# A change to a kernel

A Trainium2 kernel in raw Bass. Each change is traced through the code before it is run; then its result is given, and at the end why.

## The inputs

The reference program's inputs, by name, type and shape:

~~~text
x: float32 [128, 512]
src: int32 [4096]
dst: int32 [4096]
edge_attr_4: float32 [4096, 4]
edge_attr_8: float32 [4096, 8]
L0_gnn_ln1_w: float32 [512]
L0_gnn_ln1_b: float32 [512]
L0_gnn_w_in: float32 [1536, 512]
L0_gnn_b_in: float32 [1536]
L0_gnn_w_out: float32 [512, 512]
L0_gnn_b_out: float32 [512]
L0_gnn_ln2_w: float32 [512]
L0_gnn_ln2_b: float32 [512]
L0_gnn_w1: float32 [2048, 512]
L0_gnn_b1: float32 [2048]
L0_gnn_w2: float32 [512, 2048]
L0_gnn_b2: float32 [512]
L1_gnn_W_up0: float32 [128, 128]
L1_gnn_W_up1: float32 [128, 128]
L1_gnn_W_mlp1: float32 [8, 64]
L1_gnn_W_mlp2: float32 [64, 64]
L1_gnn_W_mlp3: float32 [64, 64]
L1_gnn_W_mlp4: float32 [64, 512]
L1_gnn_W_out0: float32 [256, 128]
L1_gnn_W_out1: float32 [256, 128]
L2_gnn_W1: float32 [512, 1024]
L2_gnn_b1: float32 [1024]
L2_gnn_W2: float32 [1024, 512]
L2_gnn_b2: float32 [512]
L2_gnn_eps: float32 [1]
L3_gnn_W1: float32 [512, 64]
L3_gnn_b1: float32 [64]
L3_gnn_W2: float32 [64, 512]
L3_gnn_b2: float32 [512]
~~~

## The kernel

This version passes the check below. Parts that the changes do not touch are left out, as marked.

~~~python
import concourse.bass as bass
from concourse import mybir
from contextlib import ExitStack
N = 128
D = 512
DB = D // 128
E = 4096
EC = E // 128
SB = 4
SBC = EC // SB
HALF = 512
H = 8
DH = D // H
F0 = 4 * D
F0B = F0 // 128
F2 = 2 * D
F2B = F2 // 128
F3 = 64
MUL = 128
RB = 8
HID = 64
EPS = 1e-5
NEG = -1e9
SILU_2MOM = 1.679177
AVG_NEIGH = 10.0
T_COUNTS, T_SOFT, T_ATTN, T_PROJ, T_NORM2, T_MLP, T_NORM3, T_LIFT = 4, 8, 9, 11, 19, 21, 26, 28
POOL_OH = 10
WARM = 11
UNROLL = 4
PATH_SCALE = SILU_2MOM * HID ** -0.5
LAG = 3
C_BQK, C_BV, C_LN1W, C_LN1B, C_LN2W, C_LN2B = 0, 8, 12, 16, 20, 24
C_B1, C_L2B1, C_EPS, C_Y = 28, 44, 52, 53
C_ALL = C_Y + 4 * EC
def gnn_stack(nc, x_d, cols_d, idx_d, srow_d, feat_d, wm1_d, wm23_d, w4_d, brow_d, b31_d,
              wqk_d, wv_d, wout_d, w1_d, w2_d, wup_d, wo_d, l2w1_d, l2w2_d, l3w1_d, l3w2_d, out_d):
    f32, bf16, f32r, i32 = mybir.dt.float32, mybir.dt.bfloat16, mybir.dt.float32r, mybir.dt.int32
    ALU, ACT, AX = mybir.AluOpType, mybir.ActivationFunctionType, mybir.AxisListType
    ctx = ExitStack()
    with ctx:
        base = (nc.sbuf_base + 63) // 64 * 64
        size = {f32: 4, f32r: 4, i32: 4, bf16: 2}
        def at(name, offset, shape, dt):
            return nc.alloc_sbuf_tensor_at(name, shape, dt, offset=offset)
        cursor = [base]
        def sb(name, shape, dt):
            n = size[dt]
            for s in shape[1:]:
                n *= s
            t = at(name, cursor[0], shape, dt)
            cursor[0] += (n + 63) // 64 * 64
            return t
        o_wqk = cursor[0]
        wqk = sb("wqk", [128, DB, 2 * D], f32)
        l2w1 = at("l2w1", o_wqk, [128, DB, F2], f32)
        o_wv = cursor[0]
        wv = sb("wv", [128, DB, D], f32)
        wout = sb("wout", [128, DB, D], f32)
        oh = at("oh", o_wv, [128, EC, 128], f32r)
        o_w1 = cursor[0]
        w1 = sb("w1", [128, 4, DB, 512], f32)
        o_w2 = cursor[0]
        w2 = sb("w2", [128, F0B, D], f32)
        wup = sb("wup", [128, 2, MUL], f32)
        wo = sb("wo", [128, 4, MUL], f32)
        wm1 = sb("wm1", [2 * RB, 128], f32)
        wm23 = sb("wm23", [128, 2, 128], f32)
        o_w4 = cursor[0]
        w4 = sb("w4", [128, 4 * MUL], f32)
        gsel = [at(f"gsel{i}", o_w4 + i * 512, [128, 128], f32r) for i in range(UNROLL)]
        w4hi = sb("w4hi", [128, 4 * MUL], f32r)
        w4lo = sb("w4lo", [128, 4 * MUL], f32r)
        l3w1 = sb("l3w1", [128, DB, F3], f32)
        l3w2 = sb("l3w2", [F3 + 1, D], f32)
        o_tpw = cursor[0]
        tpw = sb("tpw", [128, EC, 4 * MUL], f32)
        chunk_bytes = 4 * MUL * 4
        stk = [at(f"stk{s}", o_tpw + (26 + 2 * s) * chunk_bytes, [128, 2, HALF], f32r) for s in range(3)]
        stk.append(sb("stk3", [128, 2, HALF], f32r))
        qkT = at("qkT", o_tpw + 20 * chunk_bytes, [128, 8, 128], f32)
        prob = at("prob", o_tpw + 22 * chunk_bytes, [128, H, 128], f32)
        probT = at("probT", o_tpw + 24 * chunk_bytes, [128, H, 128], f32)
        l2w2 = at("l2w2", o_tpw, [128, F2B, D], f32)
        assert F2B == 8
        msg = at("msg", o_tpw + 8 * chunk_bytes, [128, 8, 128], f32)
        msgT = at("msgT", o_tpw + 10 * chunk_bytes, [128, 8, 128], f32)
        hid2T = at("hid2T", o_tpw + 12 * chunk_bytes, [128, F2B, 128], f32)
        hid0T = at("hid0T", o_wqk, [128, F0B, 128], f32)
        feat = at("feat", o_w1, [2 * RB, SB, HALF], f32)
        hid = [at(f"hid{i}", o_w1 + (i + 1) * 4 * SB * HALF, [128, SB, HALF], f32) for i in range(2)]
        ohs = at("ohs", o_w2, [128, EC, 128], bf16)
        ohd = at("ohd", o_w2 + EC * 256, [128, EC, 128], bf16)
        o = o_w1
        ysel = [at(f"ysel{i}", o + i * 1536, [128, 3, 128], f32) for i in range(UNROLL)]
        o += UNROLL * 1536
        tdot = [at(f"tdot{i}", o + i * 512, [128, 128], f32) for i in range(UNROLL)]
        o += UNROLL * 512
        src_i = at("src_i", o, [128, E], i32)
        assert o + 4 * E <= o_w2
        xup_hi = at("xup_hi", o_w2, [128, D], f32r)
        xup_lo = at("xup_lo", o_w2 + 2048, [128, D], f32r)
        o = o_w2 + 4096
        prod = [at(f"prod{i}", o + i * 3072, [128, 6, 128], f32) for i in range(UNROLL)]
        o += UNROLL * 3072
        ac_hi = [at(f"ac_hi{i}", o + i * 2048, [128, 512], f32r) for i in range(UNROLL)]
        o += UNROLL * 2048
        ac_lo = [at(f"ac_lo{i}", o + i * 2048, [128, 512], f32r) for i in range(UNROLL)]
        o += UNROLL * 2048
        assert o <= o_w2 + 4 * F0B * D
        warm = sb("warm", [128, D], bf16)
        cols = sb("cols", [128, C_ALL], f32)
        idx_i = sb("idx_i", [128, 2, EC], i32)
        end_f = sb("end_f", [128, 2, EC], f32)
        brow = sb("brow", [128, 3, D], f32)
        b31 = sb("b31", [128, F3], f32)
        ident = sb("ident", [128, 128], f32)
        iota_row = sb("iota_row", [128, 128], f32)
        iota_rb = sb("iota_rb", [128, 128], bf16)
        iota_p = sb("iota_p", [128, 1], f32)
        neghalf = sb("neghalf", [128, 1], f32)
        nscale = sb("nscale", [128, 1], f32)
# ... lines 122 to 128 left out
        hn = sb("hn", [128, D], f32)
        zn = sb("zn", [128, D], f32)
        xr = sb("xr", [128, D], f32)
        un = sb("un", [128, D], f32)
        hT = sb("hT", [128, DB, 128], f32)
        y0s = sb("y0s", [128, EC], f32)
        stats = sb("stats", [128, 6], f32)
        mv = sb("mv", [128, 2], f32)
        ve = sb("ve", [128, 1], f32)
        rstd = sb("rstd", [128, 1], f32)
        vn = sb("vn", [128, D], f32)
        smax = sb("smax", [128, H], f32)
        ssum = sb("ssum", [128, H], f32)
        srec = sb("srec", [128, H], f32)
        oT = sb("oT", [128, DB, 128], f32)
        r3 = sb("r3", [128, F3 + 1], f32)
        zT = sb("zT", [F3 + 1, 128], f32)
        assert cursor[0] <= nc.sbuf_usable_end, (cursor[0], nc.sbuf_usable_end)
        P = [ctx.enter_context(nc.psum_tensor(f"bank{i}", [128, 512], f32)) for i in range(8)]
        def sem(name):
            return ctx.enter_context(nc.semaphore(name))
        in_x, in_cols, in_idx, in_srow, in_feat, in_wm = (sem(f"in_{n}") for n in ("x", "cols", "idx", "srow", "feat", "wm"))
        in_w4, in_brow, in_wqk, in_wv, in_wout = (sem(f"in_{n}") for n in ("w4", "brow", "wqk", "wv", "wout"))
        in_small = sem("in_small")
        in_w1 = [sem(f"in_w1_{j}") for j in range(4)]
        in_w2 = [sem(f"in_w2_{j}") for j in range(4)]
        in_l2w1, in_l2w2, out_sent = sem("in_l2w1"), sem("in_l2w2"), sem("out_sent")
        consts_ready, iota_cast, zeroed, idx_cast = (
            sem(n) for n in ("consts_ready", "iota_cast", "zeroed", "idx_cast"))
        warm_ready = sem("warm_ready")
        var_ready, rstd_ready, dve_chain = sem("var_ready"), sem("rstd_ready"), sem("dve_chain")
        h_ready, hT_ready, hT_act, hT_dve = sem("h_ready"), sem("hT_ready"), sem("hT_act"), sem("hT_dve")
        rad_mm, rad_act, split_ready, w4_split = sem("rad_mm"), sem("rad_act"), sem("split_ready"), sem("w4_split")
        hi_ready, tpw_mm, tpw_act, tpw_dve = sem("hi_ready"), sem("tpw_mm"), sem("tpw_act"), sem("tpw_dve")
        onehots_pool = sem("onehots_pool")
        onehots, counts_mm, counts_ready = sem("onehots"), sem("counts_mm"), sem("counts_ready")
        qk_mm, v_mm, qk_ready, v_ready = sem("qk_mm"), sem("v_mm"), sem("qk_ready"), sem("v_ready")
        scores_mm, max_ready, exp_ready, prob_ready = sem("scores_mm"), sem("max_ready"), sem("exp_ready"), sem("prob_ready")
        probT_mm, probT_act, probT_dve = sem("probT_mm"), sem("probT_act"), sem("probT_dve")
        o_mm, o_ready, proj_mm, hb_ready, xr_ready = (
            sem("o_mm"), sem("o_ready"), sem("proj_mm"), sem("hb_ready"), sem("xr_ready"))
        up_mm, up_act, up_dve, down_mm, res_ready = sem("up_mm"), sem("up_act"), sem("up_dve"), sem("down_mm"), sem("res_ready")
        lift_mm, lift_hi, lift_ready = sem("lift_mm"), sem("lift_hi"), sem("lift_ready")
        gsel_ready, oh_ready, ysel_ready = sem("gsel_ready"), sem("oh_ready"), sem("ysel_ready")
        y0s_ready, y0_in = sem("y0s_ready"), sem("y0_in")
        t0_ready, ac_ready, ac_rounded, ac_left = sem("t0_ready"), sem("ac_ready"), sem("ac_rounded"), sem("ac_left")
        gathered, t_steps, prod_ready, scattered = sem("gathered"), sem("t_steps"), sem("prod_ready"), sem("scattered")
        msg_dve, msg_act, msgT_mm, msgT_dve, msgT_act = (
            sem("msg_dve"), sem("msg_act"), sem("msgT_mm"), sem("msgT_dve"), sem("msgT_act"))
        l1_mm, l1_done = sem("l1_mm"), sem("l1_done")
        rst_mm, rst_ready, up2_mm, up2_act, up2_dve, down2_mm, hb2_ready = (
            sem(n) for n in ("rst_mm", "rst_ready", "up2_mm", "up2_act", "up2_dve", "down2_mm", "hb2_ready"))
        r3_mm, r3_ready, z3_mm, z3_ready, out_mm, out_ready = (
            sem(n) for n in ("r3_mm", "r3_ready", "z3_mm", "z3_ready", "out_mm", "out_ready"))
        by_dve = (1, 2, 26, 27)
        def taken(c):
            n = sum(1 for k in by_dve if k <= c)
            return (tpw_dve, n) if c in by_dve else (tpw_act, c + 1 - n)
        def path_views(c):
            return (tpw[:, c, :].rearrange("p (q u) -> p q u", q=4), P[4 + c % 4][:, :].rearrange("p (q u) -> p q u", q=4))
        def y_of(c, m):
            return cols[:, bass.ds(C_Y + 4 * c + m, 1)]
        block = ctx.enter_context(nc.Block())
        @block.sync
        def _(sp):
            sp.dma_start(xs[:, :], x_d).then_inc(in_x, 16)
            sp.dma_start(idx_i[:, :, :], idx_d).then_inc(in_idx, 16)
            sp.dma_start(cols[:, :], cols_d).then_inc(in_cols, 16)
            sp.dma_start(w4[:, :], w4_d).then_inc(in_w4, 16)
            sp.dma_start(wqk[:, :, :], wqk_d).then_inc(in_wqk, 16)
            sp.dma_start(wv[:, :, :], wv_d).then_inc(in_wv, 16)
            sp.dma_start(brow[:, :, :], brow_d.partition_broadcast(128)).then_inc(in_brow, 16)
            sp.dma_start(wout[:, :, :], wout_d).then_inc(in_wout, 16)
            sp.dma_start(wup[:, :, :], wup_d).then_inc(in_small, 16)
            sp.dma_start(wo[:, :, :], wo_d).then_inc(in_small, 16)
            sp.dma_start(l3w1[:, :, :], l3w1_d).then_inc(in_small, 16)
            sp.dma_start(l3w2[:, :], l3w2_d).then_inc(in_small, 16)
            sp.dma_start(b31[:, :], b31_d.partition_broadcast(128)).then_inc(in_small, 16)
            sp.wait_ge(rad_mm, 12)
            sp.wait_ge(split_ready, 2 * SB)
            for j in range(4):
                sp.dma_start(w1[:, j, :, :], w1_d[:, j, :, :]).then_inc(in_w1[j], 16)
            sp.wait_ge(counts_mm, 2)
            for j in range(4):
                sp.dma_start(w2[:, 4 * j:4 * j + 4, :], w2_d[:, 4 * j:4 * j + 4, :]).then_inc(in_w2[j], 16)
            sp.wait_ge(up_mm, F0B)
            sp.dma_start(src_i[:, :], srow_d.partition_broadcast(128)).then_inc(in_srow, 16)
            sp.wait_ge(down_mm, 1)
            sp.dma_start(l2w1[:, :, :], l2w1_d).then_inc(in_l2w1, 16)
            sp.wait_ge(prod_ready, F2B)
            sp.dma_start(l2w2[:, :, :], l2w2_d).then_inc(in_l2w2, 16)
            for g in range(2):
                half = slice(g * 256, g * 256 + 256)
                sp.wait_ge(out_ready, g + 1)
                sp.dma_start(out_d[:, half], un[:, half]).then_inc(out_sent, 16)
            sp.wait_ge(out_sent, 32)
        @block.gpsimd
        def _(pool):
            pool.memset(neghalf[:, :], -0.5).then_inc(consts_ready, 1)
            pool.iota(iota_row[:, :], pattern=[[1, 128]], base=0, channel_multiplier=0,
                      allow_small_or_imprecise_dtypes=True).then_inc(consts_ready, 1)
            pool.iota(iota_p[:, :], pattern=[[1, 1]], base=0, channel_multiplier=1,
                      allow_small_or_imprecise_dtypes=True).then_inc(consts_ready, 1)
            pool.memset(ident[:, :], 0.0).then_inc(zeroed, 1)
            pool.wait_ge(zeroed, 1)
            pool.affine_select(out=ident[:, :], in_=ident[:, :], compare_op=ALU.not_equal, fill=1.0,
                               base=0, pattern=[[-1, 128]], channel_multiplier=1).then_inc(consts_ready, 1)
            def root(n):
                pool.wait_ge(var_ready, n)
                pool.tensor_tensor(rstd[:, :], ve[:, :], neghalf[:, :], ALU.pow).then_inc(rstd_ready, 1)
            pool.wait_ge(consts_ready, 4)
            root(1)
            root(2)
            pool.wait_ge(idx_cast, 1)
            for c in range(EC - POOL_OH, EC):
                pool.tensor_scalar(ohd[:, c, :], iota_row[:, :], end_f[:, 1, c:c + 1], None,
                                   ALU.is_equal).then_inc(onehots_pool, 1)
            pool.wait_ge(h_ready, 1)
            pool.wait_ge(in_brow, 16)
            pool.tensor_tensor(un[:, :], hn[:, :], brow[:, 0, :], ALU.add).then_inc(hb_ready, 1)
            pool.tensor_tensor(xs[:, :], xs[:, :], brow[:, 1, :], ALU.add).then_inc(hb_ready, 1)
            root(3)
            pool.wait_ge(xr_ready, 1)
            pool.wait_ge(hb_ready, 2)
            pool.tensor_tensor(xs[:, :], xs[:, :], xr[:, :], ALU.add).then_inc(hb_ready, 1)
            pool.wait_ge(proj_mm, 1)
            for c in range(EC):
                pool.tensor_scalar(oh[:, c, :], iota_row[:, :], end_f[:, 1, c:c + 1], None,
                                   ALU.is_equal).then_inc(oh_ready, 1)
            root(4)
            pool.wait_ge(in_srow, 16)
            pool.wait_ge(w4_split, 1)
            def select(c):
                if c >= UNROLL:
                    pool.wait_ge(gathered, c - UNROLL + 1)
                pool.tensor_scalar(gsel[c % UNROLL][:, :], src_i[:, c * 128:(c + 1) * 128], iota_p[:, :], None,
                                   ALU.is_equal).then_inc(gsel_ready, 1)
            for c in range(UNROLL):
                select(c)
            for c in range(EC):
                b = c % UNROLL
                pool.wait_ge(ac_rounded, c + 1)
                pool.tensor_tensor(ac_lo[b][:, :], prod[b][:, 1:5, :].rearrange("p q u -> p (q u)"), ac_hi[b][:, :],
                                   ALU.subtract).then_inc(ac_left, 1)
                if c + UNROLL < EC:
                    select(c + UNROLL)
            root(5)
            pool.wait_ge(h_ready, 5)
            pool.tensor_tensor(xs[:, :], xs[:, :], brow[:, 2, :], ALU.add).then_inc(hb2_ready, 1)
            pool.wait_ge(rstd_ready, 5)
            pool.tensor_scalar(un[:, :], hn[:, :], rstd[:, :], None, ALU.mult).then_inc(hb2_ready, 1)
            pool.wait_ge(hb2_ready, 2)
            pool.tensor_tensor(xs[:, :], xs[:, :], un[:, :], ALU.add).then_inc(hb2_ready, 1)
            root(6)
        @block.scalar
        def _(act):
            act.dma_start(feat[:, :, :], feat_d).then_inc(in_feat, 16)
            act.dma_start(wm1[:, :], wm1_d).then_inc(in_wm, 16)
            act.dma_start(wm23[:, :, :], wm23_d).then_inc(in_wm, 16)
            act.preload_act_table(ACT.Silu)
            def radial(layer):
                for s in range(SB):
                    act.wait_ge(rad_mm, SB * layer + s + 1)
                    scale = RB ** -0.5 if layer == 0 else SILU_2MOM * HID ** -0.5
                    act.activation(hid[layer % 2][:, s, :], P[4 + s][:, :], ACT.Silu,
                                   scale=scale).then_inc(rad_act, 1)
            def tpw_out(cs):
                for c in cs:
                    if c not in by_dve:
                        act.wait_ge(tpw_mm, c + 1)
                        act.activation(tpw[:, c, :], P[4 + c % 4][:, :], ACT.Copy,
                                       scale=PATH_SCALE).then_inc(tpw_act, 1)
            def xn_out(w, b):
                for j in (2, 3):
                    act.activation(hT[:, j, :], P[1][:, (j - 2) * 128:(j - 1) * 128], ACT.Identity,
                                   scale=cols[:, w + j:w + j + 1],
                                   bias=cols[:, b + j:b + j + 1]).then_inc(hT_act, 1)
            radial(0)
            act.wait_ge(in_cols, 16)
            act.wait_ge(hT_ready, 1)
            xn_out(C_LN1W, C_LN1B)
# ... lines 310 to 319 left out
            for g in range(2):
                act.wait_ge(max_ready, g + 1)
                for b in range(4):
                    s = 4 * g + b
                    act.activation(prob[:, s, :], prob[:, s, :], ACT.Exp, bias=smax[:, s:s + 1],
                                   accum_out=ssum[:, s:s + 1]).then_inc(exp_ready, 1)
            tpw_out(range(1, T_SOFT))
            act.wait_ge(probT_mm, 2)
            act.activation(probT[:, 4:8, :], P[1][:, :], ACT.Copy).then_inc(probT_act, 1)
            tpw_out(range(T_SOFT, T_NORM2))
            act.wait_ge(hT_ready, 2)
            xn_out(C_LN2W, C_LN2B)
            tpw_out(range(T_NORM2, T_MLP))
            for j in range(1, F0B, 2):
                act.wait_ge(up_mm, j + 1)
                act.activation(hid0T[:, j, :], P[j % 3][:, 0:128], ACT.Relu,
                               bias=cols[:, C_B1 + j:C_B1 + j + 1]).then_inc(up_act, 1)
            tpw_out(range(T_MLP, T_NORM3))
            act.wait_ge(hT_ready, 3)
            act.activation(hT[:, 2:4, :], P[1][:, 0:256], ACT.Copy).then_inc(hT_act, 1)
            tpw_out(range(T_NORM3, EC))
            def weigh(c, k, first):
                act.wait_ge(gathered, c + 1)
                act.activation(tdot[k][:, :], P[k][:, 128:256], ACT.Copy, scale=y_of(c, 1)).then_inc(t0_ready, 1)
                if not first:
                    act.wait_ge(scattered, c - UNROLL + 1)
                one = oh[:, bass.ds(c, 1), :].rearrange("p a n -> p (a n)").bitcast(f32)
                for m in range(3):
                    last = act.activation(ysel[k][:, m, :], one, ACT.Copy, scale=y_of(c, m + 1))
                last.then_inc(ysel_ready, 1)
            def rounded(c, k):
                act.wait_ge(ac_ready, c + 1)
                act.activation(ac_hi[k][:, :], prod[k][:, 1:5, :].rearrange("p q u -> p (q u)"),
                               ACT.Copy).then_inc(ac_rounded, 1)
            act.wait_ge(oh_ready, EC)
            for k in range(UNROLL):
                weigh(k, k, True)
                if k >= 1:
                    rounded(k - 1, k - 1)
            with act.Fori(1, EC // UNROLL) as i:
                for k in range(UNROLL):
                    weigh(i * UNROLL + k, k, False)
                    rounded(i * UNROLL + (k - 1), (k - 1) % UNROLL)
            rounded(EC - 1, UNROLL - 1)
            act.wait_ge(scattered, EC)
            act.activation(msg[:, 4:7, :], P[7][:, 0:384], ACT.Copy).then_inc(msg_act, 1)
            act.activation(msg[:, 7, :], P[7][:, 384:512], ACT.Copy, scale=3.0 ** -0.5).then_inc(msg_act, 1)
            act.wait_ge(msgT_mm, 2)
            act.activation(msgT[:, 4:8, :], P[1][:, :], ACT.Copy).then_inc(msgT_act, 1)
            for j in range(1, F2B, 2):
                act.wait_ge(up2_mm, j + 1)
                act.activation(hid2T[:, j, :], P[(1, 2, 4, 5)[j % 4]][:, 0:128], ACT.Relu,
                               bias=cols[:, C_L2B1 + j:C_L2B1 + j + 1]).then_inc(up2_act, 1)
            act.wait_ge(hT_ready, 4)
            act.activation(hT[:, 2:4, :], P[1][:, 0:256], ACT.Copy).then_inc(hT_act, 1)
        @block.vector
        def _(dve):
            chained = [0]
            def link(ins):
                chained[0] += 1
                ins.then_inc(dve_chain, 1)
                dve.wait_ge(dve_chain, chained[0])
            def stat(src):
                link(dve.bn_stats(stats[:, :], src))
                link(dve.bn_aggr(mv[:, :], stats[:, :]))
                dve.tensor_scalar(ve[:, :], mv[:, 1:2], EPS, None, ALU.add).then_inc(var_ready, 1)
            def relu_norm(n):
                stat(xs[:, :])
                link(dve.tensor_scalar(hn[:, :], xs[:, :], mv[:, 0:1], 0.0, ALU.subtract, ALU.max))
                dve.wait_ge(rstd_ready, n)
                ins = dve.tensor_scalar(hn[:, :], hn[:, :], rstd[:, :], None, ALU.mult)
                ins.then_inc(h_ready, 1)
            def relu_center():
                stat(xs[:, :])
                dve.tensor_scalar(hn[:, :], xs[:, :], mv[:, 0:1], 0.0, ALU.subtract, ALU.max).then_inc(h_ready, 1)
            def affine_norm(src, n):
                stat(src)
                dve.wait_ge(rstd_ready, n)
                dve.tensor_scalar(zn[:, :], src, mv[:, 0:1], rstd[:, :], ALU.subtract, ALU.mult)\
                   .then_inc(h_ready, 1)
            def tpw_out(cs):
                for c in cs:
                    if c not in by_dve:
                        continue
                    dve.wait_ge(tpw_mm, c + 1)
                    if c < T_MLP:
                        dve.tensor_scalar(tpw[:, c, :], P[4 + c % 4][:, :], PATH_SCALE, None,
                                          ALU.mult).then_inc(tpw_dve, 1)
                    else:
                        w, q = path_views(c)
                        dve.tensor_scalar(w[:, 1:3, :], q[:, 1:3, :], y0s[:, c:c + 1], None, ALU.mult)
                        dve.tensor_scalar(w[:, 0:4:3, :], q[:, 0:4:3, :], PATH_SCALE, None, ALU.mult).then_inc(tpw_dve, 1)
            def times_y0(c):
                dve.wait_ge(*taken(c))
                dve.tensor_scalar(tpw[:, c, 128:384], tpw[:, c, 128:384], cols[:, C_Y + 4 * c:C_Y + 4 * c + 1], None,
                                  ALU.mult).then_inc(y0_in, 1)
            dve.memset(warm[:, :], 0.0).then_inc(warm_ready, 1)
            dve.wait_ge(in_x, 16)
            relu_norm(1)
            dve.wait_ge(h_ready, 1)
            affine_norm(hn[:, :], 2)
            dve.wait_ge(consts_ready, 4)
            link(dve.tensor_copy(iota_rb[:, :], iota_row[:, :]))
            dve.wait_ge(in_idx, 16)
            dve.tensor_copy(end_f[:, :, :], idx_i[:, :, :]).then_inc(idx_cast, 1)
            dve.wait_ge(idx_cast, 1)
            def onehot(k, t, cs):
                for c in cs:
                    dve.tensor_scalar(t[:, c, :], iota_rb[:, :], end_f[:, k, c:c + 1], None,
                                      ALU.is_equal).then_inc(onehots, 1)
            onehot(0, ohs, range(12))
            dve.wait_ge(in_cols, 16)
            dve.wait_ge(hT_ready, 1)
            for j in (0, 1):
                dve.tensor_scalar(hT[:, j, :], P[0][:, j * 128:(j + 1) * 128],
                                  cols[:, C_LN1W + j:C_LN1W + j + 1], cols[:, C_LN1B + j:C_LN1B + j + 1],
                                  ALU.mult, ALU.add).then_inc(hT_dve, 1)
            dve.tensor_scalar(y0s[:, :], cols[:, C_Y:C_Y + 4 * EC:4], PATH_SCALE, None, ALU.mult).then_inc(y0s_ready, 1)
            dve.wait_ge(in_w4, 16)
            link(dve.tensor_copy(w4hi[:, :], w4[:, :]))
            dve.tensor_tensor(w4lo[:, :], w4[:, :], w4hi[:, :], ALU.subtract).then_inc(w4_split, 1)
            onehot(0, ohs, range(12, EC))
            onehot(1, ohd, range(EC - POOL_OH))
# ... lines 443 to 450 left out
            for g in range(2):
                dve.wait_ge(qk_mm, g + 1)
                dve.tensor_tensor(qkT[:, 4 * g:4 * g + 4, :],
                                  P[2 + g][:, :].rearrange("p (b n) -> p b n", b=4),
                                  cols[:, C_BQK + 4 * g:C_BQK + 4 * g + 4].unsqueeze(2).broadcast_to([128, 4, 128]),
                                  ALU.add).then_inc(qk_ready, 1)
            dve.wait_ge(counts_mm, 1)
            link(dve.tensor_tensor(adj[:, :], P[1][:, 0:128], ident[:, :], ALU.add))
            dve.tensor_scalar(eps1[:, :], cols[:, C_EPS:C_EPS + 1], 1.0, None, ALU.add).then_inc(dve_chain, 1)
            link(dve.tensor_scalar(mask[:, :], adj[:, :], 0.5, NEG, ALU.is_lt, ALU.mult))
            chained[0] += 1
# ... lines 462 to 464 left out
            for g in range(2):
# ... lines 466 to 471 left out
                link(dve.tensor_reduce(smax[:, 4 * g:4 * g + 4], prob[:, 4 * g:4 * g + 4, :], AX.X, ALU.max))
                dve.tensor_scalar(smax[:, 4 * g:4 * g + 4], smax[:, 4 * g:4 * g + 4], -1.0, None,
                                  ALU.mult).then_inc(max_ready, 1)
            tpw_out(range(0, T_SOFT))
            dve.wait_ge(counts_mm, 2)
            dve.tensor_tensor(cnt_ds[:, :], P[0][:, 0:128], ident[:, :], ALU.add).then_inc(counts_ready, 1)
            for g in range(2):
                dve.wait_ge(exp_ready, 4 * g + 4)
                link(dve.reciprocal(srec[:, 4 * g:4 * g + 4], ssum[:, 4 * g:4 * g + 4]))
                for b in range(4):
                    s = 4 * g + b
                    dve.tensor_scalar(prob[:, s, :], prob[:, s, :], srec[:, s:s + 1], None,
                                      ALU.mult).then_inc(prob_ready, 1)
            dve.wait_ge(probT_mm, 1)
# ... lines 486 to 521 left out
            dve.scalar_tensor_tensor(out=xup_lo[:, :], in0=P[2][:, :], scalar=nscale[:, :], in1=xup_hi[:, :],
                                     op0=ALU.mult, op1=ALU.subtract).then_inc(lift_ready, 1)
            def messages(c, k, first):
                g, p, t = P[k], prod[k], tdot[k]
                w = tpw[:, bass.ds(c, 1), :].rearrange("p a (q u) -> p (a q) u", q=4)
# ... lines 527 to 566 left out
            dve.wait_ge(rstd_ready, 5)
            dve.tensor_scalar(cnt_n[:, :], cnt_sd[:, :], rstd[:, :], None, ALU.mult).then_inc(h_ready, 1)
            dve.wait_ge(rst_mm, 1)
            dve.tensor_copy(hT[:, :, :], P[0][:, :].rearrange("p (b n) -> p b n", b=4)).then_inc(rst_ready, 1)
# ... lines 571 to 584 left out
            link(dve.scalar_tensor_tensor(out=r3[:, 0:F3], in0=P[2][:, 0:F3], scalar=rstd[:, :], in1=b31[:, :],
                                          op0=ALU.mult, op1=ALU.add))
            dve.tensor_scalar(r3[:, 0:F3], r3[:, 0:F3], 0.0, None, ALU.max).then_inc(r3_ready, 1)
            dve.wait_ge(z3_mm, 1)
            dve.tensor_copy(zT[:, :], P[4][0:F3 + 1, 0:128]).then_inc(z3_ready, 1)
# ... lines 590 to 594 left out
        def _(pe):
            def transposes(src, n, dsts, signal):
                for j in range(n):
                    last = pe.transpose(dsts[j], src[j], ident[:, :])
                last.then_inc(signal, 1)
            def radial(layer):
                for s in range(SB):
                    if layer == 0:
                        pe.matmul(P[4 + s][:, :], wm1[:, :], feat[:, s, :], start=True, stop=True).then_inc(rad_mm, 1)
                    else:
                        pe.wait_ge(rad_act, SB * (layer - 1) + s + 1)
                        pe.matmul(P[4 + s][:, :], wm23[:, layer - 1, :], hid[(layer - 1) % 2][:, s, :],
                                  start=True, stop=True).then_inc(rad_mm, 1)
            def paths(cs):
                for c in cs:
                    s, half, col = c // SBC, c % SBC // 4, c % 4 * 128
                    if c >= 4:
                        pe.wait_ge(*taken(c - 4))
                    h = stk[s][:, half, col:col + 128]
                    pe.matmul(P[4 + c % 4][:, :], h, w4hi[:, :], start=True, stop=False)
                    pe.matmul(P[4 + c % 4][:, :], h, w4lo[:, :], start=False, stop=True).then_inc(tpw_mm, 1)
            def counts(bank, a, b):
                for c in range(EC):
                    last = pe.matmul(bank[:, 0:128], a[:, c, :], b[:, c, :], start=c == 0, stop=c == EC - 1)
                last.then_inc(counts_mm, 1)
            def blocks(src):
                return [src[:, j * 128:(j + 1) * 128] for j in range(4)]
            two_banks = [P[j // 2][:, (j % 2) * 128:(j % 2 + 1) * 128] for j in range(4)]
            pe.wait_ge(warm_ready, 1)
            for _ in range(WARM):
                pe.matmul(P[0][:, :], warm[:, 0:128], warm[:, :], start=True, stop=True)
            pe.wait_ge(in_feat, 16)
            pe.wait_ge(in_wm, 32)
            radial(0)
            pe.wait_ge(consts_ready, 4)
# ... lines 630 to 636 left out
            for b in range(8):
                for j in range(DB):
                    last = pe.matmul(P[2 + b // 4][:, b % 4 * 128:(b % 4 + 1) * 128], wqk[:, j, b * 128:(b + 1) * 128],
                                     hT[:, j, :], start=j == 0, stop=j == DB - 1)
                if b % 4 == 3:
                    last.then_inc(qk_mm, 1)
            pe.wait_ge(in_wv, 16)
            for j in range(DB):
                last = pe.matmul(P[0][:, :], hT[:, j, :], wv[:, j, :], start=j == 0, stop=j == DB - 1)
            last.then_inc(v_mm, 1)
            pe.wait_ge(onehots, 2 * EC - POOL_OH)
# ... lines 648 to 650 left out
            for g in range(2):
                rows = slice(64 * g, 64 * g + 64)
                for b in range(4):
                    last = pe.matmul(P[2 + g][:, b * 128:(b + 1) * 128], qkT[rows, b, :], qkT[rows, 4 + b, :],
                                     start=True, stop=True)
                last.then_inc(scores_mm, 1)
            pe.wait_ge(w4_split, 1)
            pe.wait_ge(split_ready, 2 * SB)
            paths(range(0, T_COUNTS))
# ... lines 660 to 669 left out
            for g in range(2):
# ... lines 671 to 674 left out
                for b in range(4):
                    h = 2 * b + g
                    last = pe.matmul(P[2][64 * g:64 * g + 64, b * 128:(b + 1) * 128], vn[:, h * DH:(h + 1) * DH],
                                     probT[:, 4 * g + b, :], start=True, stop=True)
            last.then_inc(o_mm, 1)
            paths(range(T_ATTN, T_PROJ))
            pe.wait_ge(o_ready, 1)
            pe.wait_ge(in_wout, 16)
            for j in range(DB):
                last = pe.matmul(P[3][:, :], oT[:, j, :], wout[:, j, :], start=j == 0, stop=j == DB - 1)
            last.then_inc(proj_mm, 1)
            paths(range(T_PROJ, T_NORM2))
# ... lines 687 to 691 left out
            def down(j):
                if j % 4 == 0:
                    pe.wait_ge(in_w2[j // 4], 16)
                if j % 2:
                    pe.wait_ge(up_act, j // 2 + 1)
                else:
                    pe.wait_ge(up_dve, j // 2 + 1)
                return pe.matmul(P[3][:, :], hid0T[:, j, :], w2[:, j, :], start=j == 0, stop=j == F0B - 1)
            for f in range(F0B):
                if f % 4 == 0:
                    pe.wait_ge(in_w1[f // 4], 16)
                for j in range(DB):
                    last = pe.matmul(P[f % 3][:, 0:128], w1[:, f // 4, j, f % 4 * 128:(f % 4 + 1) * 128],
                                     hT[:, j, :], start=j == 0, stop=j == DB - 1, skip_group_check=True)
                last.then_inc(up_mm, 1)
                if f >= 2:
                    down(f - 2)
            down(F0B - 2)
            down(F0B - 1).then_inc(down_mm, 1)
            paths(range(T_MLP, T_NORM3))
            pe.wait_ge(in_small, 80)
            pe.wait_ge(h_ready, 4)
            views = [hn[:, 0:128]] + [hn[:, 128 + m:512:3] for m in range(3)]
            transposes(views, 4, two_banks, hT_ready)
            paths(range(T_NORM3, T_LIFT))
            pe.wait_ge(hT_act, 5)
            pe.wait_ge(hT_dve, 5)
            for j in range(4):
                last = pe.matmul(P[2][:, j * 128:(j + 1) * 128], hT[:, j, :], wup[:, min(j, 1), :], start=True, stop=True)
            last.then_inc(lift_mm, 1)
            paths(range(T_LIFT, EC))
            pe.wait_ge(lift_ready, 1)
            def gather(c, k, first):
                pe.wait_ge(gsel_ready, c + 1)
                if not first:
                    pe.wait_ge(prod_ready, c - UNROLL + 1)
                pe.matmul(P[k][:, :], gsel[k][:, :], xup_hi[:, :], start=True, stop=False)
                pe.matmul(P[k][:, :], gsel[k][:, :], xup_lo[:, :], start=False, stop=True).then_inc(gathered, 1)
            def scatter(c, k):
                p, first, last = prod[k], c == 0, c == EC - 1
                pe.wait_ge(ysel_ready, c + 1)
                pe.wait_ge(prod_ready, c + 1)
                for m in range(3):
                    pe.matmul(P[7][:, m * 128:(m + 1) * 128], ysel[k][:, m, :], p[:, 0, :],
                              start=first and m == 0, stop=last, skip_group_check=True)
                pe.matmul(P[7][:, 384:512], oh[:, c, :].bitcast(f32), p[:, 5, :], start=False, stop=last,
                          skip_group_check=True)
                pe.wait_ge(ac_rounded, c + 1)
                pe.matmul(P[6][:, :], oh[:, c, :], ac_hi[k][:, :], start=first, stop=False,
                          skip_group_check=True)
                pe.wait_ge(ac_left, c + 1)
                pe.matmul(P[6][:, :], oh[:, c, :], ac_lo[k][:, :], start=False, stop=last,
                          skip_group_check=True).then_inc(scattered, 1)
            pe.wait_ge(oh_ready, EC)
            for c in range(EC + LAG):
                if c == LAG:
                    pe.wait_ge(*taken(EC - 2))
                    pe.wait_ge(*taken(EC - 1))
                if c < EC:
# ... lines 751 to 763 left out
            for n, (j, ja) in enumerate(((0, 7), (4, 1), (5, 2), (6, 3))):
                g = 0 if n == 0 else 2
                pe.matmul(P[4][:, n * 128:(n + 1) * 128], msgT[:, j, :], wo[:, g, :], start=True, stop=False)
                last = pe.matmul(P[4][:, n * 128:(n + 1) * 128], msgT[:, ja, :], wo[:, g + 1, :], start=False, stop=True)
            last.then_inc(l1_mm, 1)
            pe.wait_ge(h_ready, 6)
            for j in range(DB):
                last = pe.matmul(P[0][:, j * 128:(j + 1) * 128], hn[:, j * 128:(j + 1) * 128], cnt_n[:, :],
                                 start=True, stop=True)
            last.then_inc(rst_mm, 1)
            pe.wait_ge(rst_ready, 1)
# ... lines 775 to 777 left out
            def down2(j):
                if j % 2:
                    pe.wait_ge(up2_act, j // 2 + 1)
                else:
                    pe.wait_ge(up2_dve, j // 2 + 1)
                return pe.matmul(P[3][:, :], hid2T[:, j, :], l2w2[:, j, :], start=j == 0, stop=j == F2B - 1)
            for f in range(F2B):
                for j in range(DB):
                    last = pe.matmul(P[(1, 2, 4, 5)[f % 4]][:, 0:128], l2w1[:, j, f * 128:(f + 1) * 128], hT[:, j, :],
                                     start=j == 0, stop=j == DB - 1, skip_group_check=True)
                last.then_inc(up2_mm, 1)
                if f >= 2:
# ... lines 790 to 795 left out
            pe.wait_ge(hT_act, 6)
            for j in range(DB):
                last = pe.matmul(P[2][:, 0:F3], hT[:, j, :], l3w1[:, j, :], start=j == 0, stop=j == DB - 1)
            last.then_inc(r3_mm, 1)
            pe.wait_ge(r3_ready, 2)
            pe.matmul(P[4][0:F3 + 1, 0:128], r3[:, :], cnt_ds[:, :], start=True, stop=True).then_inc(z3_mm, 1)
            pe.wait_ge(z3_ready, 1)
            for g in range(2):
                pe.matmul(P[5 + g][:, 0:256], zT[:, :], l3w2[:, g * 256:g * 256 + 256],
                          start=True, stop=True).then_inc(out_mm, 1)
def kernel(**inputs):
    import numpy as np
# ... lines 808 to 811 left out
    def per_partition(v):
        return v.reshape(-1, 128).T
    def k_major(w):
        return w.reshape(-1, 128, w.shape[1]).transpose(1, 0, 2)
    def twice(w):
        r, c = w.shape
        t = np.zeros((2 * r, 2 * c), w.dtype)
        t[:r, :c] = w
        t[r:, c:] = w
        return t
# ... lines 822 to 824 left out
    y = a['edge_attr_4'].reshape(EC, 128, 4).transpose(1, 0, 2).reshape(128, 4 * EC)
    w2b = np.concatenate([a['L3_gnn_W2'], a['L3_gnn_b2'][None]], 0)
    arrays = {
        'x': a['x'],
        'cols': np.concatenate([per_partition(b_in[:2 * D]), per_partition(b_in[2 * D:]),
                                per_partition(a['L0_gnn_ln1_w']), per_partition(a['L0_gnn_ln1_b']),
                                per_partition(a['L0_gnn_ln2_w']), per_partition(a['L0_gnn_ln2_b']),
                                per_partition(a['L0_gnn_b1']), per_partition(a['L2_gnn_b1']),
                                np.broadcast_to(a['L2_gnn_eps'], (128, 1)), y], 1),
        'idx': np.stack([src.reshape(EC, 128).T, dst.reshape(EC, 128).T], 1),
        'srow': src,
        'feat': a['edge_attr_8'].reshape(SB, 2, HALF, RB).transpose(1, 3, 0, 2).reshape(2 * RB, SB, HALF),
        'wm1': twice(a['L1_gnn_W_mlp1']),
        'wm23': np.stack([twice(a['L1_gnn_W_mlp2']), twice(a['L1_gnn_W_mlp3'])], 1),
# ... lines 839 to 843 left out
        'wout': k_major(a['L0_gnn_w_out'].T),
        'w1': k_major(a['L0_gnn_w1'].T).reshape(128, DB, 4, 512).transpose(0, 2, 1, 3),
        'w2': k_major(a['L0_gnn_w2'].T),
        'wup': np.stack([a['L1_gnn_W_up0'], a['L1_gnn_W_up1']], 1),
# ... lines 848 to 855 left out
    args = [nc.dram_tensor(k, v.shape, _mybir.dt.from_np(v.dtype), kind="ExternalInput").ap() for k, v in arrays.items()]
    out = nc.dram_tensor("out", (N, D), _mybir.dt.float32, kind="ExternalOutput").ap()
# ... lines 858 to 861 left out
~~~

## The check

Each version is built for the chip and then run in the instruction-level simulator with its race detector on. The run must end, and the outputs must be finite and agree with the reference within bounds. A version can fail by a data race, a semaphore race, a deadlock, NaN or inf, wrong values, a read of memory that it has not written, or a refusal by the build. The simulator fills memory that was never written with NaN and refuses most reads of bytes that still belong to an earlier tile.

## Change 1, to the kernel above

~~~diff
--- before.py
+++ after.py
@@ -65,9 +65,7 @@
         wo = sb("wo", [128, 4, MUL], f32)
         wm1 = sb("wm1", [2 * RB, 128], f32)
         wm23 = sb("wm23", [128, 2, 128], f32)
-        o_w4 = cursor[0]
         w4 = sb("w4", [128, 4 * MUL], f32)
-        gsel = [at(f"gsel{i}", o_w4 + i * 512, [128, 128], f32r) for i in range(UNROLL)]
         w4hi = sb("w4hi", [128, 4 * MUL], f32r)
         w4lo = sb("w4lo", [128, 4 * MUL], f32r)
         l3w1 = sb("l3w1", [128, DB, F3], f32)
@@ -86,17 +84,20 @@
         msgT = at("msgT", o_tpw + 10 * chunk_bytes, [128, 8, 128], f32)
         hid2T = at("hid2T", o_tpw + 12 * chunk_bytes, [128, F2B, 128], f32)
         hid0T = at("hid0T", o_wqk, [128, F0B, 128], f32)
+        assert 4 * 128 * (F0B + EC // 2) <= 4 * DB * 2 * D
+        o_src = (o_wqk + 4 * 128 * F0B, o_w1)
+        src_i = [at(f"src_i{g}", o_src[g], [128, E // 2], i32) for g in range(2)]
+        gsel = [at(f"gsel{g}", o_src[g], [128, EC // 2, 128], f32r) for g in range(2)]
         feat = at("feat", o_w1, [2 * RB, SB, HALF], f32)
         hid = [at(f"hid{i}", o_w1 + (i + 1) * 4 * SB * HALF, [128, SB, HALF], f32) for i in range(2)]
         ohs = at("ohs", o_w2, [128, EC, 128], bf16)
         ohd = at("ohd", o_w2 + EC * 256, [128, EC, 128], bf16)
-        o = o_w1
+        o = o_w1 + 4 * 128 * (EC // 2)
         ysel = [at(f"ysel{i}", o + i * 1536, [128, 3, 128], f32) for i in range(UNROLL)]
         o += UNROLL * 1536
         tdot = [at(f"tdot{i}", o + i * 512, [128, 128], f32) for i in range(UNROLL)]
         o += UNROLL * 512
-        src_i = at("src_i", o, [128, E], i32)
-        assert o + 4 * E <= o_w2
+        assert o <= o_w2
         xup_hi = at("xup_hi", o_w2, [128, D], f32r)
         xup_lo = at("xup_lo", o_w2 + 2048, [128, D], f32r)
         o = o_w2 + 4096
@@ -211,9 +212,12 @@
             sp.wait_ge(counts_mm, 2)
             for j in range(4):
                 sp.dma_start(w2[:, 4 * j:4 * j + 4, :], w2_d[:, 4 * j:4 * j + 4, :]).then_inc(in_w2[j], 16)
+            sp.wait_ge(qk_mm, 2)
+            sp.dma_start(src_i[0][:, :], srow_d[0:E // 2].partition_broadcast(128)).then_inc(in_srow, 16)
             sp.wait_ge(up_mm, F0B)
-            sp.dma_start(src_i[:, :], srow_d.partition_broadcast(128)).then_inc(in_srow, 16)
+            sp.dma_start(src_i[1][:, :], srow_d[E // 2:E].partition_broadcast(128)).then_inc(in_srow, 16)
             sp.wait_ge(down_mm, 1)
+            sp.wait_ge(gathered, EC // 2)
             sp.dma_start(l2w1[:, :, :], l2w1_d).then_inc(in_l2w1, 16)
             sp.wait_ge(prod_ready, F2B)
             sp.dma_start(l2w2[:, :, :], l2w2_d).then_inc(in_l2w2, 16)
@@ -255,23 +259,21 @@
             for c in range(EC):
                 pool.tensor_scalar(oh[:, c, :], iota_row[:, :], end_f[:, 1, c:c + 1], None,
                                    ALU.is_equal).then_inc(oh_ready, 1)
+            def select(c):
+                g, i = divmod(c, EC // 2)
+                pool.tensor_scalar(gsel[g][:, i, :], src_i[g][:, i * 128:(i + 1) * 128], iota_p[:, :], None, ALU.is_equal).then_inc(gsel_ready, 1)
+            pool.wait_ge(in_srow, 16)
+            for c in range(EC // 2):
+                select(c)
             root(4)
-            pool.wait_ge(in_srow, 16)
-            pool.wait_ge(w4_split, 1)
-            def select(c):
-                if c >= UNROLL:
-                    pool.wait_ge(gathered, c - UNROLL + 1)
-                pool.tensor_scalar(gsel[c % UNROLL][:, :], src_i[:, c * 128:(c + 1) * 128], iota_p[:, :], None,
-                                   ALU.is_equal).then_inc(gsel_ready, 1)
-            for c in range(UNROLL):
-                select(c)
+            pool.wait_ge(in_srow, 32)
             for c in range(EC):
                 b = c % UNROLL
                 pool.wait_ge(ac_rounded, c + 1)
                 pool.tensor_tensor(ac_lo[b][:, :], prod[b][:, 1:5, :].rearrange("p q u -> p (q u)"), ac_hi[b][:, :],
                                    ALU.subtract).then_inc(ac_left, 1)
-                if c + UNROLL < EC:
-                    select(c + UNROLL)
+                if c % 2 == 0:
+                    select(EC // 2 + c // 2)
             root(5)
             pool.wait_ge(h_ready, 5)
             pool.tensor_tensor(xs[:, :], xs[:, :], brow[:, 2, :], ALU.add).then_inc(hb2_ready, 1)
@@ -338,9 +340,10 @@
             act.wait_ge(hT_ready, 3)
             act.activation(hT[:, 2:4, :], P[1][:, 0:256], ACT.Copy).then_inc(hT_act, 1)
             tpw_out(range(T_NORM3, EC))
-            def weigh(c, k, first):
+            def first_product(c, k):
                 act.wait_ge(gathered, c + 1)
                 act.activation(tdot[k][:, :], P[k][:, 128:256], ACT.Copy, scale=y_of(c, 1)).then_inc(t0_ready, 1)
+            def weigh(c, k, first):
                 if not first:
                     act.wait_ge(scattered, c - UNROLL + 1)
                 one = oh[:, bass.ds(c, 1), :].rearrange("p a n -> p (a n)").bitcast(f32)
@@ -353,11 +356,15 @@
                                ACT.Copy).then_inc(ac_rounded, 1)
             act.wait_ge(oh_ready, EC)
             for k in range(UNROLL):
+                first_product(k, k)
+                if k == 1:
+                    rounded(0, 0)
                 weigh(k, k, True)
-                if k >= 1:
+                if k >= 2:
                     rounded(k - 1, k - 1)
             with act.Fori(1, EC // UNROLL) as i:
                 for k in range(UNROLL):
+                    first_product(i * UNROLL + k, k)
                     weigh(i * UNROLL + k, k, False)
                     rounded(i * UNROLL + (k - 1), (k - 1) % UNROLL)
             rounded(EC - 1, UNROLL - 1)
@@ -725,8 +732,9 @@
                 pe.wait_ge(gsel_ready, c + 1)
                 if not first:
                     pe.wait_ge(prod_ready, c - UNROLL + 1)
-                pe.matmul(P[k][:, :], gsel[k][:, :], xup_hi[:, :], start=True, stop=False)
-                pe.matmul(P[k][:, :], gsel[k][:, :], xup_lo[:, :], start=False, stop=True).then_inc(gathered, 1)
+                sel = gsel[c // (EC // 2)][:, c % (EC // 2), :]
+                pe.matmul(P[k][:, :], sel, xup_hi[:, :], start=True, stop=False)
+                pe.matmul(P[k][:, :], sel, xup_lo[:, :], start=False, stop=True).then_inc(gathered, 1)
             def scatter(c, k):
                 p, first, last = prod[k], c == 0, c == EC - 1
                 pe.wait_ge(ysel_ready, c + 1)
~~~

### Trace

1. Hunks in order.
 - Layout: `w4` loses its `gsel` alias. `src_i` and `gsel` become two halves of 16 blocks, one at `o_wqk + 8192`, one at `o_w1`. `ysel` and `tdot` move up by 8192 bytes.
 - SP: two `srow_d` DMAs on `in_srow` (16 each), the first after `qk_mm` 2, the second after `up_mm` 16. `l2w1` also waits for `gathered` 16.
 - Pool: `select` works in place. Selections 0..15 come before `root(4)`; 16..31 go one per even trip of the `ac_lo` loop. The waits `w4_split` and `gathered` go.
 - ACT: `weigh` is split into `first_product` and `weigh`; `rounded(0, 0)` moves earlier.
 - PE: `gather` reads `gsel[c // 16][:, c % 16, :]`.

2. Bytes. `wqk` is 4*1024*4 = 16384 bytes per partition. `hid0T` takes 16*512 = 8192 at its start; `src_i[0]` takes 2048*4 = 8192 after it. The assert compares 16384 with 16384 and holds. `w1` is 32768 bytes; `src_i[1]` fills 0..8191, `ysel` 8192..14335, `tdot` 14336..16383. Everything ends before `o_w2`, and no new cursor allocation is made.

3. Does the first DMA overwrite live `wqk`? The last `qk_mm` increment sits on the final matmul of b=7, and matmuls complete in program order, so `sp.wait_ge(qk_mm, 2)` covers every printed read of `wqk`. The second DMA waits for `up_mm` 16, the last read of `w1`. ACT writes `ysel` and `tdot` after its own `up_mm` wait for j=15, so those bytes are free too.

4. Is the in-place selection legal? Block i reads `src_i[g][:, i*128:(i+1)*128]` and writes `gsel[g][:, i, :]`, the same 512 bytes, 4-byte elements both ways, one element onto itself. All operands are SBUF. No later block reads those bytes as integers.

5. Are the removed waits needed? `w4_split` protected `w4`, which `gsel` no longer touches. `gathered` protected the reuse of four slots; now each of 32 blocks has its own place. For `l2w1`, which overwrites `gsel[0]`, `sp.wait_ge(gathered, EC // 2)` comes after gather 15, the last reader of that half. Gathers 0..15 need only selections 0..15, so SP itself is not stuck there.

6. Is `in_srow` sound? Pool waits for 16, then 32. Nothing printed makes the second DMA's issue follow the first DMA's completion: `up_mm` depends on the MLP, and Pool's `root(3)`, which feeds norm 2, stands before the `in_srow` wait. The Trainium skill says two DMAs sharing a semaphore can together fill a count meant for the first. So `in_srow >= 16` could in principle be met by a mixture. The first DMA is normally long finished, as sixteen fp32 up groups lie between; whether the detector separates two DMAs of one issuing queue is not shown. This is a possible semaphore fault.

7. Run the gather pipeline. Selection c >= 16 is made on Pool trip t = 2*(c-16), after `pool.wait_ge(ac_rounded, t + 1)`.
 - First trips: selections 0..15 exist beforehand. Selection 16 comes on trip 0, 17 on trip 2.
 - Middle: gather 20 needs selection 20, trip 8, `ac_rounded` 9. That is far behind gather 20, so it is available.
 - Near the end: selection 29 is on trip 26, selection 30 on trip 28, selection 31 on trip 30. The lead over the consumer shrinks by one each two trips. The removed code made selection 31 on trip 27, four ahead.

8. How far behind must `rounded` run? ACT's order within one trip k of the Fori is `first_product(i*4 + k)`, `weigh(i*4 + k)`, `rounded(i*4 + k - 1)`. The Trainium skill states that ScalarE's queue is strict FIFO, so `rounded(c-1)` cannot pass `first_product(c)`, whose first line is `act.wait_ge(gathered, c + 1)`.
 - For c=30: `first_product(30)` needs gather 30, selection 30, Pool trip 28, `ac_rounded` 29, which is `rounded(28)`. On ACT this follows `first_product(29)`, which needs selection 29 from trip 26. That is earlier and met.
 - For c=31 (i=7, k=3): `first_product(31)` waits for `gathered` 32. Only `gather(31)` gives the 32nd increment. `gather` begins with `pe.wait_ge(gsel_ready, c + 1)`, so it needs `gsel_ready` 32.
 - The 32nd `gsel_ready` increment is `select(31)`: 16 early ones plus trips 0, 2, ..., 30, which are 16 more. Trip 30 first waits for `ac_rounded` 31.
 - The 31st `ac_rounded` increment is `rounded(30)`, which stands on ACT after `first_product(31)`.

9. Does anything break the cycle? `rounded` is the only printed user that increments `ac_rounded`, once per c. The ACT prologue does `rounded(0)`, then 1 and 2; the loop does 3..30; `rounded(EC - 1, ...)` is the 32nd. At i=7, k=3 exactly 30 increments have happened. `select` has no other caller after the first 16. Parts of the PE loop and of `messages` are left out, but the cycle uses only printed waits: ACT on `gathered`, PE on `gsel_ready`, Pool on `ac_rounded`. No ordering of the left-out lines can supply the missing increment. The early `rounded(0, 0)` helps only the prologue.

10. Remaining places. The PE index c // 16, c % 16 matches the divmod in `select`. `tdot` and `ysel` in the split ACT code keep their former operands and waits.

11. Weighing. The cycle at c=31 is reached on every schedule: Pool trip 30 waits for `rounded(30)`, ACT waits for gather 31, PE waits for selection 31. The `in_srow` count is a weaker fault, met earlier only if the detector treats the two DMAs as unordered. The forecast is a deadlock near the end of the message loop, with the semaphore race as the alternative.

Verdict before the run: it deadlocks (chance of passing: 3 in 100).

### Result

The version failed with a semaphore race.

~~~text
SemaphoreRace: SP (I-175) increments semaphore 103:in_srow from 16 to 32 and is not ordered after Pool (I-255)'s wait for it >= 16, which can be met by SP (I-173) (incremented it to 16) and also by this update: on hardware the wait may pass after either.
~~~

## Trying a fix

Step 6 found it: `I-173` is the `src_i[0]` DMA, `I-175` the `src_i[1]` DMA, and `I-255` carries Pool's wait for 16. SP must wait for `in_srow` 16 before issuing `I-175`. The patch also spreads selections over trips 0..15, curing steps 8 and 9's separate deadlock.

~~~diff
--- before.py
+++ after.py
@@ -215,4 +215,5 @@
             sp.wait_ge(qk_mm, 2)
             sp.dma_start(src_i[0][:, :], srow_d[0:E // 2].partition_broadcast(128)).then_inc(in_srow, 16)
+            sp.wait_ge(in_srow, 16)
             sp.wait_ge(up_mm, F0B)
             sp.dma_start(src_i[1][:, :], srow_d[E // 2:E].partition_broadcast(128)).then_inc(in_srow, 16)
@@ -273,6 +274,6 @@
                 pool.tensor_tensor(ac_lo[b][:, :], prod[b][:, 1:5, :].rearrange("p q u -> p (q u)"), ac_hi[b][:, :],
                                    ALU.subtract).then_inc(ac_left, 1)
-                if c % 2 == 0:
-                    select(EC // 2 + c // 2)
+                if c < EC // 2:
+                    select(EC // 2 + c)
             root(5)
             pool.wait_ge(h_ready, 5)
~~~

The second DMA's increment now follows the full first increment, so only the first can meet Pool's wait for 16. Selection 31 moves to trip 15, which needs only `ac_rounded` 16, so gather 31 no longer waits for `rounded(30)`. The selections still number 32 and no bytes move. The new SP wait needs only the first DMA to finish. The left-out message code and a further hidden race are the remaining risks; a pass is likely. Chance of passing: 90 in 100.

The patched version passed the check.

The pass confirms that the two hunks together are accepted; neither was tested alone, no run reported the deadlock, and the patched version was not run on a chip. The patch cures the race and gives up overlap between the two `src_i` DMAs; in-place selection stays. "SP must wait for `in_srow` 16" is too strong: giving each DMA its own semaphore would also mend it.

## Why change 1 failed

The deciding rule comes from the message: an update that can also meet a wait must be ordered after that wait or after the increments which that wait counted. The added SP wait supplies the second of these. Before the change one DMA used the semaphore, so its count had one source.

A second fault needs its own rule: a producer must not wait for work that any engine does only after a result that depends on the product. Here Pool makes the selection, PE gathers with it, and ACT does the awaited `rounded(30)` only after that gather.

A chip could be harmed by the race. The Trainium skill's DMA page says a DMA's increments come from up to 16 engines finishing independently. With two DMAs in flight on one semaphore, the later one's early completions can fill the count while the earlier has not fully landed. `select` would then read stale `src_i[0]`. The up matmuls stand between the two issues, but they do not order the second DMA after the first one's completion. No version was run on a chip.

The trace in hindsight. Step 6 found the pair but left it open: "whether the detector separates two DMAs of one issuing queue is not shown". Step 11 then ranked it below the cycle. A shared issuing queue does not order the two completions, since nothing is ordered across DMA engines. Step 6 itself found that no printed line orders the second DMA after the first's completion, and that `root(3)`, which feeds the MLP, stands before Pool's wait, so that `up_mm` does not order the second DMA after that wait either. Together these settled the race, whose wait Pool reaches before its `ac_lo` loop.

The cycle in steps 8 and 9 holds on recount, but no run showed it: the failing version stopped at the race, and the patched version no longer has the cycle. There `select(31)` is on trip 15, behind `ac_rounded` 16. That is the increment of `rounded(15)`, which ACT issues long before `first_product(31)`.

To carry over. When one load is split into two DMAs on one semaphore, check that the second DMA is ordered after every wait for the first count, or after the first DMA's completion; a shared issuing queue does not supply that order. Weigh such a race by where its wait stands, ahead of a deadlock that comes only late in a loop.
